# A change to a kernel

A Trainium2 kernel in raw Bass. Each change is traced through the code before it is run; then its result is given, and at the end why.

## The reference

~~~python
import numpy as np
import jax
import jax.numpy as jnp
def _softmax(x, axis=-1):
    return jax.nn.softmax(x, axis=axis)
def _gelu(x):
    return jax.nn.gelu(x, approximate=True)
def _silu(x):
    return jax.nn.silu(x)
def _sigmoid(x):
    return jax.nn.sigmoid(x)
def _layernorm(x, axis=-1, eps=1e-05):
    m = jnp.mean(x, axis=axis, keepdims=True)
    v = jnp.var(x, axis=axis, keepdims=True)
    return (x - m) / jnp.sqrt(v + eps)
def _scatter_add(tgt, idx, src, axis=0):
    return tgt.at[idx].add(src)
def _segment_sum(src, seg, n):
    return jax.ops.segment_sum(src, seg, n)
kernel_name = 'mk_gnn_resnorm_d1_gnn_r32_950bf6'
def setup_inputs(seed: int=0):
    np.random.seed(seed)
    _w = jnp.asarray
    def _rec_inputs():
        import jax
        import jax.numpy as jnp
        _gk = jax.random.key(seed)
        x = -0.000202 + 1 * jax.random.normal(jax.random.fold_in(_gk, 1), (50000, 128), jnp.float32)
        src = jax.random.randint(jax.random.fold_in(_gk, 2), (50000,), 0, 50000, jnp.int32)
        dst = jnp.minimum((50000 * jax.random.uniform(jax.random.fold_in(_gk, 3), (50000,)) ** 2.0).astype(jnp.int32), 49999)
        _o = jnp.argsort(dst, stable=True)
        src = src[_o]
        dst = dst[_o]
        edge_attr_3 = -0.000451519 + 1.00018 * jax.random.normal(jax.random.fold_in(_gk, 12), (50000, 3), jnp.float32)
        edge_weight = jax.random.uniform(jax.random.fold_in(_gk, 13), (50000,), jnp.float32, 0.0, 0.999998)
        return (x, src, dst, edge_attr_3, edge_weight)
    x, src, dst, edge_attr_3, edge_weight = _rec_inputs()
    def _L0_gnn_setup():
        import jax, jax.numpy as jnp
        import numpy as np
        N = 50000
        E = 25000
        MUL = 32
        NB = 8
        R_MAX = 1.0
        AVG = 16.0
        SQ3 = 3.0 ** 0.5
        def _radial_embedding(r):
            x = jnp.clip(r / R_MAX, 0.0, 1.0)
            centers = jnp.arange(NB, dtype=jnp.float32) / (NB - 1)
            sigma = 1.0 / (NB - 1)
            emb = jnp.exp(-0.5 * ((x[:, None] - centers[None, :]) / sigma) ** 2)
            emb = emb * NB ** 0.5 * (r <= R_MAX).astype(jnp.float32)[:, None]
            return emb
        key = jax.random.key(seed)
        k = jax.random.split(key, 12)
        inp = {'node_feats': jax.random.normal(k[0], (N, 4 * MUL), dtype=jnp.float32), 'edge_vec': jax.random.normal(k[1], (E, 3), dtype=jnp.float32), 'edge_length': jax.random.uniform(k[2], (E,), dtype=jnp.float32), 'senders': jax.random.randint(k[3], (E,), 0, N, dtype=jnp.int32), 'receivers': jax.random.randint(k[4], (E,), 0, N, dtype=jnp.int32), 'num_nodes': N, 'W_up0': jax.random.normal(k[5], (MUL, MUL), dtype=jnp.float32), 'W_up1': jax.random.normal(k[6], (MUL, MUL), dtype=jnp.float32), 'mlp_w0': jax.random.normal(k[7], (NB, 64), dtype=jnp.float32) / NB ** 0.5, 'mlp_b0': jnp.zeros((64,), dtype=jnp.float32), 'mlp_w1': jax.random.normal(k[8], (64, 64), dtype=jnp.float32) / 8.0, 'mlp_b1': jnp.zeros((64,), dtype=jnp.float32), 'mlp_w2': jax.random.normal(k[9], (64, 4 * MUL), dtype=jnp.float32) / 8.0, 'mlp_b2': jnp.zeros((4 * MUL,), dtype=jnp.float32), 'W_out0': jax.random.normal(k[10], (2 * MUL, MUL), dtype=jnp.float32), 'W_out1': jax.random.normal(k[11], (2 * MUL, MUL), dtype=jnp.float32)}
        return inp
    _L0_gnn_all = _L0_gnn_setup()
    _L0_gnn_in = {k: v for k, v in _L0_gnn_all.items() if k in ('W_up0', 'W_up1', 'mlp_w0', 'mlp_b0', 'mlp_w1', 'mlp_b1', 'mlp_w2', 'mlp_b2', 'W_out0', 'W_out1')}
    del _L0_gnn_all
    return {'x': x, 'src': src, 'dst': dst, 'edge_attr_3': edge_attr_3, 'edge_weight': edge_weight, 'L0_gnn_W_up0': _L0_gnn_in['W_up0'], 'L0_gnn_W_up1': _L0_gnn_in['W_up1'], 'L0_gnn_mlp_w0': _L0_gnn_in['mlp_w0'], 'L0_gnn_mlp_b0': _L0_gnn_in['mlp_b0'], 'L0_gnn_mlp_w1': _L0_gnn_in['mlp_w1'], 'L0_gnn_mlp_b1': _L0_gnn_in['mlp_b1'], 'L0_gnn_mlp_w2': _L0_gnn_in['mlp_w2'], 'L0_gnn_mlp_b2': _L0_gnn_in['mlp_b2'], 'L0_gnn_W_out0': _L0_gnn_in['W_out0'], 'L0_gnn_W_out1': _L0_gnn_in['W_out1']}
def reference(x, src, dst, edge_attr_3, edge_weight, L0_gnn_W_up0, L0_gnn_W_up1, L0_gnn_mlp_w0, L0_gnn_mlp_b0, L0_gnn_mlp_w1, L0_gnn_mlp_b1, L0_gnn_mlp_w2, L0_gnn_mlp_b2, L0_gnn_W_out0, L0_gnn_W_out1):
    import jax
    import jax.numpy as jnp
    def _L0_gnn_ref(node_feats, edge_vec, edge_length, senders, receivers, num_nodes, W_up0, W_up1, mlp_w0, mlp_b0, mlp_w1, mlp_b1, mlp_w2, mlp_b2, W_out0, W_out1):
        import jax, jax.numpy as jnp
        import numpy as np
        N = 50000
        E = 25000
        MUL = 32
        NB = 8
        R_MAX = 1.0
        AVG = 16.0
        SQ3 = 3.0 ** 0.5
        def _radial_embedding(r):
            x = jnp.clip(r / R_MAX, 0.0, 1.0)
            centers = jnp.arange(NB, dtype=jnp.float32) / (NB - 1)
            sigma = 1.0 / (NB - 1)
            emb = jnp.exp(-0.5 * ((x[:, None] - centers[None, :]) / sigma) ** 2)
            emb = emb * NB ** 0.5 * (r <= R_MAX).astype(jnp.float32)[:, None]
            return emb
        f32 = jnp.float32
        rhat = edge_vec / (jnp.linalg.norm(edge_vec, axis=-1, keepdims=True) + 1e-12)
        Y1 = SQ3 * rhat
        emb = _radial_embedding(edge_length)
        h = jax.nn.silu(emb @ mlp_w0 + mlp_b0)
        h = jax.nn.silu(h @ mlp_w1 + mlp_b1)
        w = (h @ mlp_w2 + mlp_b2).reshape(-1, 4, MUL)
        s = node_feats[:, :MUL]
        v = node_feats[:, MUL:].reshape(-1, MUL, 3)
        xs = s @ W_up0 / f32(MUL) ** 0.5
        xv = jnp.einsum('nmc,mk->nkc', v, W_up1) / f32(MUL) ** 0.5
        ss = xs[senders]
        vv = xv[senders]
        m0 = w[:, 0] * ss
        m1 = w[:, 1][:, :, None] * ss[:, :, None] * Y1[:, None, :]
        m2 = w[:, 2][:, :, None] * vv
        m3 = w[:, 3] * (jnp.einsum('emc,ec->em', vv, Y1) / SQ3)
        mid_s = jnp.concatenate([m0, m3], axis=1)
        mid_v = jnp.concatenate([m1, m2], axis=1)
        msg_s = jax.ops.segment_sum(mid_s, receivers, num_segments=num_nodes)
        msg_v = jax.ops.segment_sum(mid_v, receivers, num_segments=num_nodes)
        out_s = msg_s @ W_out0 / f32(2 * MUL) ** 0.5
        out_v = jnp.einsum('nmc,mk->nkc', msg_v, W_out1) / f32(2 * MUL) ** 0.5
        out = jnp.concatenate([out_s, out_v.reshape(-1, 3 * MUL)], axis=1)
        return out / max(AVG, 1e-08)
    x = _layernorm(x + _L0_gnn_ref(x, edge_attr_3, edge_weight, src, dst, 50000, L0_gnn_W_up0, L0_gnn_W_up1, L0_gnn_mlp_w0, L0_gnn_mlp_b0, L0_gnn_mlp_w1, L0_gnn_mlp_b1, L0_gnn_mlp_w2, L0_gnn_mlp_b2, L0_gnn_W_out0, L0_gnn_W_out1), axis=-1)
    return x
_drawn_inputs = setup_inputs
def setup_inputs(seed=0):
    import zlib
    import numpy as np
    out = dict(_drawn_inputs(seed))
    spreads = {'L0_gnn_mlp_b0': (0.0, 0.8), 'L0_gnn_mlp_b1': (0.0, 0.8), 'L0_gnn_mlp_b2': (0.0, 0.8)}
    factors = {'edge_attr_3': 3.121,
     'edge_weight': 3.14,
     'L0_gnn_W_up0': 3.032,
     'L0_gnn_W_up1': 2.972,
     'L0_gnn_W_out0': 4.398}
    for name, (base, spread) in spreads.items():
        noise = np.random.default_rng([zlib.crc32(name.encode()), seed]).standard_normal(out[name].shape)
        drawn = base * np.exp(spread * noise) if base else spread * noise
        out[name] = jnp.asarray(drawn.astype(out[name].dtype))
    for name, factor in factors.items():
        out[name] = (out[name] * factor).astype(out[name].dtype)
    return out
~~~

## The kernel

This version passes the check below. Parts that the changes do not touch are left out, as marked.

~~~python
from contextlib import ExitStack
import concourse.bass as bass
from concourse import mybir
from concourse.alu_op_type import AluOpType as ALU
F32 = mybir.dt.float32
I32 = mybir.dt.int32
ACT = mybir.ActivationFunctionType
AX_X = mybir.AxisListType.X
P = 128
N = 50000
E = 50000
D = 128
MUL = 32
NB = 8
HID = 64
AVG = 16.0
EPS = 1e-5
G = 4
ROWE = G * P
UNITS = -(-E // ROWE)
FULL = E // ROWE
TILES = UNITS * G
PAIRS = UNITS // 2
AHEAD = 5
ROW = 1
APACE = 8
APART = 2
RING = 8
SRING = 16
SKIPPED = G + 1
FIRST = 10
REST_UNITS = UNITS - FIRST
IN_LOOP = 12
BODY = 16
BODIES = (UNITS - IN_LOOP) // BODY
LAST = IN_LOOP + BODY * BODIES
SP_UNITS = tuple(range(IN_LOOP + 5, UNITS, BODY // 2))
SP_ROWS = 16
ACT_UNITS = tuple(range(IN_LOOP + BODY - 1, LAST, BODY))
ACT_ROWS = (12, 8, 12, 8, 12, 8, 12, 8, 12, 8, 12, 8, 8)
STATS_AFTER = 4
NORM_AFTER = STATS_AFTER + 1
RATE = 3 / 4
FAR = 100.0
DENSE_FROM = 4
SPARE = (G + 1) * P
MIDW = 9 * MUL
ROWS = 13
CHUNK = P * ROWS
STEP = CHUNK - 6
CHUNKS = 30
REST_ROWS = 2
REST = P * REST_ROWS
PIECE = 1250
PIECES = N // PIECE
PIECES_FIRST = 2
ROUNDS = 3
SSTEPS = 5 + 3 * ROUNDS
RSQRT_BITS = float(0x5f3759df)
assert E <= FULL * ROWE + 3 * P and UNITS % 2 == 0 and AHEAD <= FIRST <= SRING and BODY % SRING == BODY % RING == 0 and (FIRST - 2) % G == 0 and FIRST % 16 == 10 % 16 and (UNITS - 2) % G == 0 and UNITS <= P and FULL == UNITS - 1 and FULL >= 96
assert NORM_AFTER > STATS_AFTER and IN_LOOP // 2 > NORM_AFTER and sum(ACT_ROWS) == P and CHUNKS % 2 == 0 and PIECES % 2 == 0 and N % PIECE == 0 and N - CHUNK - (CHUNKS - 1) * STEP in range(REST + 1)
def bass_gnn(nc, x, src, dst, edge_vec, edge_len, W_up0, W_up1, w0, b0, w1, b1, w2, b2, W_out0, W_out1, out):
    acc = nc.dram_tensor("acc", (N + SPARE, D), F32, kind="Internal").ap()
    ctx = ExitStack()
    with ctx:
        def sb(name, shape, dt=F32):
            return ctx.enter_context(nc.sbuf_tensor(name, shape, dt))
        def psum(name, shape):
            return ctx.enter_context(nc.psum_tensor(name, shape, F32))
        def sem(name):
            return ctx.enter_context(nc.semaphore(name))
# ... lines 72 to 92 left out
        def lent(n, slot, at):
            flat_slot = total[0:n, slot, :, :].rearrange("p r d -> p (r d)")
            return flat_slot[:, at * ROWE:(at + 1) * ROWE]
# ... lines 96 to 112 left out
        ID_LISTS = ((sp_ids, SP_UNITS[2:], G - 1, BODY // 2), (act_ids, ACT_UNITS, G - 2, BODY))
# ... lines 114 to 138 left out
        by_row = sb("by_row", [P, 3, D])
# ... lines 140 to 164 left out
        ps_sT = psum("ps_sT", [P, G * P])
# ... lines 166 to 185 left out
        tables = sem("tables")
        dve_pre = sem("dve_pre")
        act_pre = sem("act_pre")
        dump_ready = sem("dump_ready")
        prepared = sem("prepared")
        directions_ready = sem("directions_ready")
        weights = sem("weights")
        zeroed = sem("zeroed")
        index_in = sem("index_in")
        index_first = sem("index_first")
        first_in = sem("first_in")
        first_f32 = sem("first_f32")
        first_ps = sem("first_ps")
        src_in = sem("src_in")
        ids_in = sem("ids_in")
        act_passed = sem("act_passed")
        src_f32 = sem("src_f32")
        src_ps = sem("src_ps")
        backward_ready = sem("backward_ready")
        sender_cleared = sem("sender_cleared")
        pool_passed = sem("pool_passed")
        sp_passed = sem("sp_passed")
        gathered = [[sem(f"gathered{b}_{i}") for i in range(G)] for b in range(2)]
        row_in = [sem(f"row_in{b}") for b in range(3)]
        basis_staged = sem("basis_staged")
        basisT_ps = sem("basisT_ps")
        senderT_ps = sem("senderT_ps")
        dst_ps = sem("dst_ps")
        basisT_ready = sem("basisT_ready")
        senderT_ready = sem("senderT_ready")
        hid0_ps = sem("hid0_ps")
# ... lines 217 to 242 left out
        WEIGHT_DMAS = 1 + 3 + G + 2 + 2 + 4 + 1 + 4
        def flat(to, v, w):
            rows = to[:, :, :].rearrange("r q p -> r (q p)") if w == 1 else to[:, :, :, :].rearrange("r q p c -> r (q p c)")
            return rows, v if w == 1 else v.rearrange("e c -> (e c)")
        def load_rows(engine, rows, values, r0, r1, n, landed):
            engine.dma_start(rows, values[r0 * n:r1 * n].rearrange("(r e) -> r e", r=r1 - r0)).then_inc(landed, 16)
        def load_last(engine, row, values, w, landed, pad):
            n = (E - FULL * ROWE) * w
            engine.dma_start(row[:, 0:n], values[FULL * ROWE * w:E * w].rearrange("(r e) -> r e", r=1)).then_inc(landed, 16)
            if pad:
                engine.dma_start(row[:, n:ROWE * w], values[0:ROWE * w - n].rearrange("(r e) -> r e", r=1)).then_inc(landed, 16)
        def load_main(engine, to, v, w, landed):
            rows, values = flat(to, v, w)
            load_rows(engine, rows[0:96, :], values, 0, 96, ROWE * w, landed)
        def load_end(engine, to, v, w, landed, pad):
            rows, values = flat(to, v, w)
            load_rows(engine, rows[96:FULL, :], values, 96, FULL, ROWE * w, landed)
            load_last(engine, rows[FULL:UNITS, :], values, w, landed, pad)
        def column(v):
            return v.rearrange("(k a) -> k a", a=1)
        def wide(a, axis, n):
            a = a.unsqueeze(axis)
            shape = list(a.shape)
            shape[axis] = n
            return a.broadcast_to(shape)
        def turns(a, w):
            if w == G:
                return a[:, 0:2, :].rearrange("p w (r q) -> p r w q", q=2)
            return a[:, 2:UNITS, :].rearrange("p (j w) r -> p w j r", w=G)[:, w]
        def row_tiles(a, w):
            if w == G:
                return a[:, :, 0:2].rearrange("p (q w) r -> p r w q", w=2)
            return a[:, w, 2:UNITS].rearrange("p (j r) -> p j r", r=G)
        PARTS = (G, 0, 1, 2, 3)
        def slots_done(v, i):
            missing = 2 if v % 2 == SKIPPED // G and i == SKIPPED % G else 0
            return slot_done[v % 2][i], 16 * (v // 2 + 2 - missing)
        LANES = ((SP_UNITS, G - 1, (0, 1)), (ACT_UNITS, G - 2, (2,)))
        def row_slot(u, i):
            for units, slot, buffers in LANES:
                if i == slot and u in units:
                    return buffers[units.index(u) % len(buffers)]
        def fetched(u, i):
            if u < 2:
                return slot_done[u][i], 16
            for units, slot, buffers in LANES:
                if i == slot and u in units:
                    return row_in[row_slot(u, i)], 16 * P * (units.index(u) // len(buffers) + 1)
            skipped = sum(row_slot(v, i) is not None for v in range(u % 2, u, 2))
            return gathered[u % 2][i], 16 * (u // 2 - skipped)
        def fetched_in_body(j, k, i):
            to, count_first = fetched(IN_LOOP + k, i)
            count_next = fetched(IN_LOOP + BODY + k, i)[1]
            return to, count_first + (count_next - count_first) * j
        def ids_of(u, i):
            return src_raw[UNITS - 3 - (u - 2) // G * G - i:UNITS - 2 - (u - 2) // G * G - i, (u - 2) % G, :]
        def single_rows(engine, kind, u, i, ids, a, n):
            _, ids = nc.values_load_multi_w_load_instructions(
                ids[:, a:a + n], engines=(kind,),
                min_val=0, max_val=N - 1, skip_runtime_bounds_check_because="src names rows of x")
            for p in range(n):
                engine.dma_start(by_row[a + p:a + p + 1, row_slot(u, i), :], x[bass.ds(ids[p], 1), :]
                                 ).then_inc(row_in[row_slot(u, i)], 16)
        @block.sync
        def _(sp):
            rows, values = flat(src_first, src, 1)
            load_last(sp, rows[FIRST - 1:FIRST, :], values, 1, first_in, pad=True)
            sp.wait_ge(first_in, 16 * 3)
            load_main(sp, dst_raw, dst, 1, edges_in)
            load_main(sp, vec_raw, edge_vec, 3, edges_in)
            load_end(sp, vec_raw, edge_vec, 3, edges_in, pad=True)
            sp.wait_ge(cleared, 1)
            load_end(sp, dst_raw, dst, 1, edges_in, pad=False)
            sp.wait_ge(zeroed, 1)
            sp.dma_start(acc[N:N + SPARE, :].rearrange("(p k) d -> p k d", p=P), zeros[:, :, :]).then_inc(spare_rows, 16)
            def copy(h, b, waits=True):
                if waits:
                    sp.wait_ge(acc_init[b], 16 * h)
                    sp.sem_inc(sp_passed, 1)
                rows = bass.ds(N - PIECE - (2 * h + b) * PIECE, PIECE)
                to, of = (a[rows, :].rearrange("n d -> (n d)").rearrange("(p f) -> p f", p=P) for a in (acc, x))
                sp.dma_start(to, of).then_inc(acc_init[b], 16)
            for k in range(PIECES_FIRST):
                copy(k // 2, k % 2, waits=k >= 2)
# ... lines 327 to 346 left out
            def load_ids():
                sp.wait_ge(scatter_tables, 1)
                for ids, units, i, apart in ID_LISTS:
                    row = UNITS - 3 - (units[0] - 2) // G * G - i - apart * (len(units) - 1)
                    column0 = (units[0] - 2) % G * P
                    rows = src[0:apart * len(units) * ROWE].rearrange("(t r e) -> t r e", r=apart, e=ROWE)
                    sp.dma_start(ids, rows[:, row:row + 1, column0:column0 + P].rearrange("t r e -> r t e")
                                 ).then_inc(ids_in, 16)
            sp.wait_ge(src_in, 16)
            for h in range(PIECES_FIRST // 2, PIECES // 2):
                for b in range(2):
                    copy(h, b)
                if 2 <= h < 2 + 2 * P // SP_ROWS:
                    u = SP_UNITS[(h - 2) * SP_ROWS // P]
                    single_rows(sp, mybir.EngineType.SP, u, G - 1, ids_of(u, G - 1), (h - 2) * SP_ROWS % P, SP_ROWS)
                if h == 2 + P // SP_ROWS:
                    load_ids()
            for b in range(2):
                sp.wait_ge(acc_init[b], 16 * (PIECES // 2))
            sp.wait_ge(tables, 1)
            def load(h, b):
                c = 2 * h + b
                sp.wait_ge(stats_ready, c + 1)
                sp.wait_ge(normed_ready, c + 1)
                sp.dma_start(total[:, bass.ds(2 * (h % 2) + b, 1), :, :].rearrange("p b r d -> p (b r d)"),
                             acc[bass.ds(N - CHUNK - c * STEP, CHUNK), :].rearrange("(p r) d -> p (r d)", p=P)
                             ).then_inc(total_in[b], 16)
            def landed(j):
                for i in range(G):
                    missing = 32 if i == SKIPPED % G else 0
                    if not isinstance(j, int) or 16 * j + 32 > missing:
                        sp.wait_ge(slot_done[1][i], 16 * j + 32 - missing)
            def store(h, b):
                c = 2 * h + b
                sp.wait_ge(normed_ready, c + 5)
                sp.wait_ge(stored[1 - b], 16 * h + 16 + 16 * b)
                sp.sem_inc(sp_passed, 1)
                sp.dma_start(out[bass.ds(N - CHUNK - c * STEP, CHUNK), :].rearrange("(p r) d -> p (r d)", p=P),
                             normed[:, b, :, :].rearrange("p r d -> p (r d)")).then_inc(stored[b], 16)
            def orders_of(at):
                order = sp.value_load(dense_orders[0:1, bass.ds(at, 1)], min_val=0, max_val=2 * CHUNKS - 2)
                return [(order // 4, b, (order // 2 if b else order) % 2) for b in range(2)]
            def rows_of(first, j, step):
                if step == 0:
                    sp.wait_ge(senderT_ps, first + BODY * j - BODY + 1)
                    sp.sem_inc(sp_passed, 1)
                at = SP_UNITS[2:].index(first) + BODY // (BODY // 2) * j
                ids = sp_ids[:, bass.ds(len(SP_UNITS) - 3 - at, 1), :].rearrange("p t e -> p (t e)")
                single_rows(sp, mybir.EngineType.SP, first, G - 1, ids, SP_ROWS * step, SP_ROWS)
            def pair(j, rows=None):
                if not isinstance(j, int) or j < PAIRS - 1:
                    for h, b, now in orders_of(j + 1):
                        with sp.If(now):
                            store(h, b)
                if rows is not None:
                    rows_of(*rows)
                for h, b, now in orders_of(j + NORM_AFTER):
                    with sp.If(now):
                        landed(j)
                        load(h, b)
                if rows is not None:
                    rows_of(rows[0], rows[1], rows[2] + 1)
            half_body = P // SP_ROWS // 2
            sp.wait_ge(ids_in, 16 * len(ID_LISTS))
            for j in range(IN_LOOP // 2):
                pair(j)
            with sp.Fori(0, BODIES - 1) as j:
                for m in range(BODY // 2):
                    first = SP_UNITS[2 + m // half_body]
                    pair(IN_LOOP // 2 + BODY // 2 * j + m, (first, j, 2 * (m % half_body)))
            for j in range(LAST // 2 - BODY // 2, PAIRS):
                m = j - (LAST // 2 - BODY // 2)
                pair(j, (SP_UNITS[-1], 0, 2 * m) if m < half_body else None)
            done = sp.value_load(done_count[0:1, 0:1], min_val=0, max_val=CHUNKS)
            half = sp.value_load(done_half[0:1, 0:1], min_val=0, max_val=CHUNKS // 2 - 1)
            with sp.If(done % 2):
                landed(PAIRS - 1)
                load(half, 1)
            with sp.If(CHUNKS // 2 - (done + 1) // 2):
# ... lines 426 to 437 left out
        def _(pool):
# ... lines 439 to 449 left out
            for k in range(NB):
                pool.memset(minus_k[:, k:k + 1], float(-k))
            pool.memset(ident[:, :], 0.0)
            pool.iota(by_index[:, :], [[1, PAIRS]], base=0, channel_multiplier=0,
# ... lines 454 to 460 left out
            def landed(n):
                return slots_done(n // G, n % G)
            def gather(u, i):
                n = G * u + i
                if n == SKIPPED or row_slot(u, i) is not None:
                    return
                back = u - 2 if row_slot(u - 2, i) is None else u - 4
                if back >= 0 and G * back + i != SKIPPED:
                    pool.wait_ge(*fetched(back, i))
                pool.indirect_dma_start(sender[:, u % SRING, i, :], None, x,
                                        bass.IndirectOffsetOnAxis(ap=index[:, u, 0, i:i + 1], axis=0)
                                        ).then_inc(fetched(u, i)[0], 16)
            def order_of(v):
                return pool.value_load(scatter_orders[0:1, v:v + 1], min_val=2, max_val=2 * PIECES - 1)
            def begin_scatters(v, order):
                pool.wait_ge(acc_init[0], 16 * (order // 4) + 16)
                pool.wait_ge(acc_init[1], 16 * ((order + 2) // 4))
                pool.wait_ge(rows_ready, v + 1)
                pool.wait_ge(msg_ready, v + 1)
            def scatter(v, i, meets):
# ... lines 481 to 484 left out
                for of in (n - far, n - far - 1) if n - 1 == SKIPPED else (n - far,):
                    if of >= 0 and of != SKIPPED:
                        pool.wait_ge(*landed(of))
                for of in range(n - far + 1, n) if i == 0 or n - 1 == SKIPPED else (n - 1,):
                    if of >= 0 and of != SKIPPED:
# ... lines 490 to 496 left out
            for u in range(AHEAD):
                for i in range(G):
                    n = G * u + i
                    of = n - APART
                    if n >= APACE and of != SKIPPED:
                        pool.wait_ge(*fetched(of // G, of % G))
                    gather(u, i)
            pool.wait_ge(index_in, 1)
# ... lines 505 to 519 left out
        def _(pe):
# ... lines 521 to 549 left out
            pe.wait_ge(loaded, 16 * WEIGHT_DMAS)
            def turn(u, k, j=None):
                b = k % 2
                pe.wait_ge(basis_staged, u + 1)
# ... lines 554 to 575 left out
            def hidden0(u, k):
                b = k % 2
                pe.wait_ge(basisT_ready, u + 1)
                for q in range(2):
                    mm = pe.matmul(ps_hid[:, q, :], mlp0[:, q, :], basisT[:, b, :], start=True, stop=True)
                mm.then_inc(hid0_ps, 1)
            def hidden1(u, k):
                pe.wait_ge(hid0_ready, u + 1)
                pe.matmul(ps_hid[:, 2:4, :], mlp1[:, :], hid0[:, k % 2, :], start=True, stop=True
                          ).then_inc(hid1_ps, 1)
            def project_up(u, k):
                b = k % 2
                pe.wait_ge(senderT_ready, u + 1)
                if k >= 1:
                    pe.wait_ge(up_used, u)
                for i in range(G):
                    mm = pe.matmul(ps_up[:, i, :], senderT[:, b, P * i:P * (i + 1)], up[:, :], start=True, stop=True)
                mm.then_inc(up_ps, 1)
            def radial(u, k):
                b = k % 2
                pe.wait_ge(hid1_ready, u + 1)
                for i in range(G):
                    mm = pe.matmul(ps_wts[:, i, :], hid1[:, b, P * (i // 2):P * (i // 2 + 1)], mlp2[:, i % 2, :],
                                   start=True, stop=True)
                mm.then_inc(wts_ps, 1)
            def sums(v, k, r):
                b = k % 2
                if r == 0:
                    pe.wait_ge(mid_ready, v + 1)
                if k >= 1:
                    pe.wait_ge(sum_ready[r], v)
                for i in range(2):
                    for h in range(2):
                        mm = pe.matmul(ps_sum[r][:, i, h, :], mid[:, b, 2 * r + i, P * h:P * (h + 1)],
                                       same[:, b, 2 * r + i, :], start=True, stop=True)
                mm.then_inc(sum_ps[r], 1)
            def project_out(v, k):
                b = k % 2
                if k >= 1:
                    pe.wait_ge(msg_ready, v)
                for i in range(G):
                    if i % 2 == 0:
                        pe.wait_ge(sum_ready[i // 2], v + 1)
                    for h in range(2):
                        mm = pe.matmul(ps_msg[:, i, 2 * MUL * h:2 * MUL * (h + 1)], sumT[:, b, i, h, :],
                                       outw[:, h, :], start=True, stop=True)
                mm.then_inc(msg_ps, 1)
            def unit(u, k, following=True, tail=False, j=None):
                if not tail:
                    hidden0(u, k)
                    project_up(u, k)
                if k >= 1:
                    sums(u - 1, k - 1, 0)
                if not tail:
                    hidden1(u, k)
                if k >= 1:
                    sums(u - 1, k - 1, 1)
                if not tail:
                    radial(u, k)
                if following and not tail:
                    turn(u + 1, k + 1, j)
                if k >= 1:
                    project_out(u - 1, k - 1)
# ... lines 639 to 648 left out
        def _(act):
# ... lines 650 to 684 left out
            def stage(u, k):
                b = k % 2
                act.copy(basis[:, b, :].rearrange("p (i k) -> p i k", k=NB), basis_all[:, bass.ds(u * G, G), :])
                act.copy(dst_now[:, b, :], dst_all[:, bass.ds(u, 1), :].rearrange("p v i -> p (v i)")
                         ).then_inc(basis_staged, 1)
            def sums_out(v, k, r):
                b = k % 2
                act.wait_ge(sum_ps[r], v + 1)
                act.copy(sumT[:, b, 2 * r:2 * r + 2, :, :], ps_sum[r][:, :, :, :]).then_inc(sum_ready[r], 1)
            def msg_out(v, k):
                b = k % 2
                act.wait_ge(msg_ps, v + 1)
                if k >= RING:
                    for i in range(G):
                        missing = 32 if b == SKIPPED // G and i == SKIPPED % G else 0
                        if not isinstance(v, int) or 8 * (v - b) - 8 * RING + 32 > missing:
                            act.wait_ge(slot_done[b][i], 8 * (v - b) - 8 * RING + 32 - missing)
                act.copy(msg[:, k % RING, :, 0:MUL], ps_msg[:, :, 0:MUL])
                act.copy(msg[:, k % RING, :, MUL:D].rearrange("p i (k c) -> p i c k", c=3),
                         ps_msg[:, :, MUL:D].rearrange("p i (c k) -> p i c k", c=3)).then_inc(msg_ready, 1)
            def turned(u, k, stage_next=True):
                b = k % 2
                act.wait_ge(basisT_ps, u + 1)
                act.copy(basisT[:, b, :], ps_hid[0:G * NB, 2, :]).then_inc(basisT_ready, 1)
                act.wait_ge(senderT_ps, u + 1)
                act.copy(senderT[:, b, :], ps_sT[:, :]).then_inc(senderT_ready, 1)
                if stage_next:
                    stage(u + 2, k)
            def silu0(u, k):
                act.wait_ge(hid0_ps, u + 1)
                act.activation(hid0[:, k % 2, :], ps_hid[:, 0:2, :].rearrange("p q e -> p (q e)"), ACT.Silu,
                               bias=bias0[:, :]).then_inc(hid0_ready, 1)
            def unit(u, k, tail=False, meanwhile=None, body=None):
                b = k % 2
                if not tail:
                    silu0(u, k)
                if k >= 1:
                    sums_out(u - 1, k - 1, 0)
                if not tail:
                    act.wait_ge(hid1_ps, u + 1)
                    act.activation(hid1[:, b, :], ps_hid[:, 2:4, :].rearrange("p q e -> p (q e)"), ACT.Silu,
                                   bias=bias1[:, :]).then_inc(hid1_ready, 1)
                if k >= 1:
                    sums_out(u - 1, k - 1, 1)
                if meanwhile is not None:
                    meanwhile()
                if not tail and not (isinstance(u, int) and u + 1 >= UNITS):
                    turned(u + 1, k + 1, stage_next=not isinstance(u, int) or u + 3 < UNITS)
                if body is not None and k - IN_LOOP < len(ACT_ROWS):
                    rows_of(body, k - IN_LOOP)
                if k >= 1:
                    msg_out(u - 1, k - 1)
            def rows_of(j, step):
                if step == 0:
                    act.wait_ge(senderT_ps, ACT_UNITS[0] + BODY * j - BODY + 1)
                    act.sem_inc(act_passed, 1)
                ids = act_ids[:, bass.ds(len(ACT_UNITS) - 1 - j, 1), :].rearrange("p t e -> p (t e)")
                single_rows(act, mybir.EngineType.Activation, ACT_UNITS[0], G - 2, ids, sum(ACT_ROWS[:step]), ACT_ROWS[step])
            act.wait_ge(prepared, 3)
            act.wait_ge(act_pre, 2)
            act.sem_inc(stats_ready, 2)
            act.sem_inc(normed_ready, 4)
            def normalise(h, b, part, rows=ROWS, store=False):
                c = 2 * h + b
                if part == 0:
                    act.wait_ge(shift_ready, c + 1)
                    act.wait_ge(stored[b], 16 * h + 16)
                quarter = bass.ds(2 * (h % 2) + b, 1)
                half = (rows + 1) // 2
                for r in (range(half, rows) if part else range(half)):
                    mm = act.activation(normed[:, b, r, :],
                                        total[:, quarter, r, :].rearrange("p b d -> p (b d)"), ACT.Identity,
                                        scale=rstd[:, b, r:r + 1], bias=shift[:, b, r:r + 1])
# ... lines 758 to 763 left out
                act.wait_ge(stored[1 - b], 16 * h + 16 + 16 * b)
                to = out[bass.ds(N - CHUNK - c * STEP, CHUNK) if rows == ROWS else slice(0, REST), :]
                act.dma_start(to.rearrange("(p r) d -> p (r d)", p=P),
                              normed[:, b, 0:rows, :].rearrange("p r d -> p (r d)")).then_inc(stored[b], 16)
            def pair(j, k, body=None):
                order = act.value_load(dense_orders[0:1, bass.ds(j, 1)], min_val=0, max_val=2 * CHUNKS - 2)
                for part in range(2):
                    def dense():
                        for b in range(2):
                            with act.If((order // 2 if b else order) % 2):
                                normalise(order // 4, b, part)
                    unit(2 * j + part, k + part, meanwhile=dense, body=body)
            stage(0, 0)
            stage(1, 1)
            turned(0, 0)
            for u in range(IN_LOOP):
                unit(u, u)
            act.wait_ge(tables, 1)
            act.wait_ge(ids_in, 16 * len(ID_LISTS))
            with act.Fori(0, BODIES) as j:
                for m in range(BODY // 2):
                    pair(IN_LOOP // 2 + BODY // 2 * j + m, IN_LOOP + 2 * m, j)
            for j in range(LAST // 2, PAIRS):
                pair(j, 2 * j)
            unit(UNITS, UNITS, tail=True)
            done = act.value_load(done_count[0:1, 2:3], min_val=0, max_val=CHUNKS)
            half = act.value_load(done_half[0:1, 2:3], min_val=0, max_val=CHUNKS // 2 - 1)
            with act.If(done % 2):
                for part in range(2):
                    normalise(half, 1, part, store=True)
            with act.If(CHUNKS // 2 - (done + 1) // 2):
                with act.Fori((done + 1) // 2, CHUNKS // 2) as h:
                    for b in range(2):
                        for part in range(2):
# ... lines 798 to 801 left out
        def _(dve):
# ... lines 803 to 817 left out
            for a in least:
                dve.memset(a[:, :], float(N))
            dve.wait_ge(src_ps, 1)
            for w in range(G):
# ... lines 822 to 834 left out
            for w in PARTS:
                dve.tensor_scalar(turns(low[:, :, :], w), row_tiles(ps_high[0:1, :, :], w), -1.0, float(N - 1),
                                  ALU.mult, ALU.add)
                mm = dve.tensor_scalar(turns(high[:, :, :], w), row_tiles(ps_low[0:1, :, :], w), -1.0, float(N - 1),
                                       ALU.mult, ALU.add)
            mm.then_inc(prepared, 1)
# ... lines 841 to 854 left out
            def directions():
                dve.wait_ge(act_pre, 3)
                dve.tensor_scalar(norm[:, :], norm[:, :], 1e-12, None, ALU.add).then_inc(dve_pre, 1)
                dve.wait_ge(dve_pre, 6)
                dve.reciprocal(norm[:, :], norm[:, :]).then_inc(dve_pre, 1)
                dve.wait_ge(dve_pre, 7)
                dve.tensor_tensor(vec_all[:, :, :], vec_all[:, :, :], wide(norm[:, :], 2, 3), ALU.mult
                                  ).then_inc(directions_ready, 1)
                dve.wait_ge(directions_ready, 1)
            steps = [0]
            def link(ins):
                steps[0] += 1
                ins.then_inc(table_step, 1)
                dve.wait_ge(table_step, steps[0])
            def make_scatter_orders():
                lo, hi = (a[:, :, :].rearrange("p v i -> p (v i)") for a in (low, high))
                spans = [(apart, apart if apart < 3 else 2 * G) for apart in range(1, 4)]
                for apart, first in spans:
                    dve.tensor_tensor(meet[:, apart - 1, first:TILES], hi[:, first - apart:TILES - apart],
                                      lo[:, first:TILES], ALU.is_ge)
                    mm = dve.tensor_tensor(meet_too[:, apart - 1, first:TILES], hi[:, first:TILES],
                                           lo[:, first - apart:TILES - apart], ALU.is_ge)
                link(mm)
                for apart, first in spans:
                    mm = dve.tensor_tensor(meet[:, apart - 1, first:TILES], meet[:, apart - 1, first:TILES],
                                           meet_too[:, apart - 1, first:TILES], ALU.mult)
                link(mm)
                for apart in (1, 2):
                    link(dve.tensor_tensor(meet[:, 0, :], meet[:, 0, :], meet[:, apart, :], ALU.max))
                link(dve.tensor_reduce(meet_unit[:, :], meet[:, 0, :].rearrange("p (v i) -> p v i", i=G), AX_X, ALU.max))
                link(dve.tensor_reduce(pieces[:, :], high[:, :, :], AX_X, ALU.max))
                link(dve.tensor_scalar(piece_int[:, :], pieces[:, :], -(PIECE - 1) / 2, 1.0 / PIECE, ALU.add, ALU.mult))
                link(dve.tensor_copy(pieces[:, :], piece_int[:, :]))
                link(dve.tensor_scalar(pieces[:, :], pieces[:, :], 1.0, float(PIECES - 1), ALU.max, ALU.min))
                dve.scalar_tensor_tensor(out=scatter_orders[:, :], in0=pieces[:, :], scalar=2.0, in1=meet_unit[:, :],
                                         op0=ALU.mult, op1=ALU.add).then_inc(scatter_tables, 1)
            def make_dense_orders():
                link(dve.tensor_reduce(least[0][:, 0:UNITS], low[:, :, :], AX_X, ALU.min))
                link(dve.tensor_copy(least[1][:, 0:UNITS], least[0][:, 1:UNITS + 1]))
                now, reach = 1, 1
                link(dve.tensor_scalar(least[0][:, 0:UNITS], least[1][:, 0:UNITS], float(N), None, ALU.min))
                now = 0
                while reach < UNITS:
                    link(dve.tensor_tensor(least[1 - now][:, 0:UNITS], least[now][:, 0:UNITS],
                                           least[now][:, reach:UNITS + reach], ALU.min))
                    now, reach = 1 - now, 2 * reach
                by_pair = least[now][:, 0:UNITS].rearrange("p (j b) -> p j b", b=2)[:, :, 1]
                link(dve.tensor_scalar(final_int[:, :], by_pair, -(STEP - 1) / 2 - (CHUNK - STEP), 1.0 / STEP, ALU.add, ALU.mult))
                link(dve.tensor_copy(rising[:, :], final_int[:, :]))
                link(dve.tensor_scalar(rising[:, :], rising[:, :], float(CHUNKS), 0.0, ALU.min, ALU.max))
                link(dve.memset(rising[:, 0:DENSE_FROM], 0.0))
                link(dve.scalar_tensor_tensor(out=least[0][:, P:P + PAIRS], in0=by_index[:, :], scalar=-RATE,
                                              in1=rising[:, :], op0=ALU.mult, op1=ALU.add))
                now, reach = 0, 1
                while reach < PAIRS:
                    link(dve.tensor_tensor(least[1 - now][:, P:P + PAIRS], least[now][:, P:P + PAIRS],
                                           least[now][:, P - reach:P + PAIRS - reach], ALU.min))
                    now, reach = 1 - now, 2 * reach
                link(dve.scalar_tensor_tensor(out=least[now][:, P:P + PAIRS], in0=by_index[:, :], scalar=RATE,
                                              in1=least[now][:, P:P + PAIRS], op0=ALU.mult, op1=ALU.add))
                link(dve.tensor_scalar(final_int[:, :], least[now][:, P:P + PAIRS], -0.4, None, ALU.add))
                link(dve.tensor_copy(final[:, 1:1 + PAIRS], final_int[:, :]))
                for k, after in enumerate((0, STATS_AFTER, NORM_AFTER)):
                    done = final[:, PAIRS - after:PAIRS - after + 1]
                    dve.tensor_copy(done_count[:, k:k + 1], done)
                    link(dve.tensor_scalar(done_odd[:, k:k + 1], done, float(CHUNKS - 1), None, ALU.min))
                    dve.tensor_scalar(done_half[:, k:k + 1], done_odd[:, k:k + 1], -0.5, 0.5, ALU.add, ALU.mult)
                link(dve.tensor_tensor(fresh[:, :], final[:, 1:1 + PAIRS], final[:, 0:PAIRS], ALU.subtract))
                link(dve.tensor_scalar(rising[:, :], final[:, 1:1 + PAIRS], -1.0, 0.0, ALU.add, ALU.max))
                link(dve.tensor_scalar(final_int[:, :], rising[:, :], -0.5, 0.5, ALU.add, ALU.mult))
                link(dve.tensor_copy(half_chunk[:, :], final_int[:, :]))
                link(dve.scalar_tensor_tensor(out=rising[:, :], in0=half_chunk[:, :], scalar=-2.0, in1=rising[:, :],
                                              op0=ALU.mult, op1=ALU.add))
                link(dve.scalar_tensor_tensor(out=fresh[:, :], in0=rising[:, :], scalar=1.0, in1=fresh[:, :],
                                              op0=ALU.add, op1=ALU.mult))
                dve.scalar_tensor_tensor(out=dense_orders[:, NORM_AFTER:NORM_AFTER + PAIRS], in0=half_chunk[:, :],
                                         scalar=4.0, in1=fresh[:, :], op0=ALU.mult, op1=ALU.add).then_inc(tables, 1)
                dve.wait_ge(tables, 1)
            make_scatter_orders()
            dve.wait_ge(loaded, 16 * WEIGHT_DMAS)
            def equal_receivers(u, k):
                b = k % 2
                dst_col = dst_all[:, bass.ds(u, 1), :].rearrange("p v i -> p (v i)")
                dve.wait_ge(dst_ps, u + 1)
                if k >= 2:
                    dve.wait_ge(sum_ps[1], u - 1)
                dve.tensor_tensor(same[:, b, :, :], ps_dst[:, :, :], wide(dst_col, 2, P), ALU.is_equal
                                  ).then_inc(same_ready, 1)
                dve.wait_ge(same_ready, u + 1)
                for i in range(G):
                    mm = dve.tensor_tensor_reduce(junk[:, b, i, :], same[:, b, i, :], earlier[:, :], 1.0, 0.0,
                                                  ALU.mult, ALU.add, count[:, b, i:i + 1])
                mm.then_inc(counted, 1)
            def receiver_rows(u, k, step):
                b = k % 2
                if step == 0:
                    dve.wait_ge(counted, u + 1)
                    dve.scalar_tensor_tensor(out=rowf[:, b, :], in0=count[:, b, :], scalar=1.0,
                                             in1=gap_all[:, bass.ds(u, 1), :].rearrange("p v i -> p (v i)"),
                                             op0=ALU.min, op1=ALU.mult).then_inc(rowf_ready, 1)
                else:
                    dve.wait_ge(rowf_ready, u + 1)
                    dve.tensor_tensor(index[:, bass.ds(u, 1), 1, :].rearrange("p s i -> p (s i)"),
                                      rowf[:, b, :], dst_all[:, bass.ds(u, 1), :].rearrange("p v i -> p (v i)"),
                                      ALU.add).then_inc(rows_ready, 1)
            def products(u, k):
                b = k % 2
                y = vec_all[:, bass.ds(u * G, G), :]
                w, md = wts[:, b, :, :], mid[:, b, :, :]
                s, v = ps_up[:, :, 0:MUL], ps_up[:, :, MUL:D].rearrange("p i (c k) -> p i c k", c=3)
# ... lines 965 to 987 left out
            def unit(u, k, following=True):
                products(u, k)
                if following:
                    equal_receivers(u + 1, k + 1)
            def moments(h, b, rows=ROWS):
                c = 2 * h + b
                quarter = bass.ds(2 * (h % 2) + b, 1)
                dve.wait_ge(total_in[b], 16 * h + 16)
                for r in range(rows):
                    mm = dve.bn_stats(stats[:, r, :], total[:, quarter, r, :].rearrange("p b d -> p (b d)"))
                mm.then_inc(stats_ready, 1)
            def statistics(h, b, rows=ROWS):
# ... lines 1000 to 1002 left out
                rs, sh = (a[:, b, 0:rows] for a in (rstd, shift))
                step = SSTEPS * c
                dve.wait_ge(stats_ready, c + 3)
                dve.tensor_tensor(mn, st[:, :, 1], st[:, :, 4], ALU.add)
                dve.tensor_tensor(vr, st[:, :, 2], st[:, :, 5], ALU.add)
                dve.tensor_tensor(hg, st[:, :, 1], st[:, :, 4], ALU.subtract).then_inc(stat_step, 1)
                dve.wait_ge(stat_step, step + 1)
                dve.scalar_tensor_tensor(out=gs, in0=hg, scalar=0.25, in1=hg, op0=ALU.mult, op1=ALU.mult)
                dve.tensor_scalar(vr, vr, 1.0 / D, EPS, ALU.mult, ALU.add).then_inc(stat_step, 1)
                dve.wait_ge(stat_step, step + 2)
                dve.tensor_tensor(vr, vr, gs, ALU.add).then_inc(stat_step, 1)
                dve.wait_ge(stat_step, step + 3)
                dve.tensor_scalar(bt, vr.bitcast(I32), 1, None, ALU.logical_shift_right).then_inc(stat_step, 1)
                dve.wait_ge(stat_step, step + 4)
                dve.wait_ge(normed_ready, c + 3)
                dve.tensor_scalar(rs.bitcast(I32), bt, -1.0, RSQRT_BITS, ALU.mult, ALU.add).then_inc(stat_step, 1)
                for k in range(ROUNDS):
                    dve.wait_ge(stat_step, step + 5 + 3 * k)
                    dve.tensor_tensor(gs, rs, rs, ALU.mult).then_inc(stat_step, 1)
                    dve.wait_ge(stat_step, step + 6 + 3 * k)
                    dve.scalar_tensor_tensor(out=gs, in0=gs, scalar=-0.5, in1=vr, op0=ALU.mult, op1=ALU.mult
                                             ).then_inc(stat_step, 1)
                    dve.wait_ge(stat_step, step + 7 + 3 * k)
                    dve.scalar_tensor_tensor(out=rs, in0=gs, scalar=1.5, in1=rs, op0=ALU.add, op1=ALU.mult
                                             ).then_inc(stat_step, 1)
                dve.wait_ge(stat_step, step + SSTEPS)
                dve.scalar_tensor_tensor(out=sh, in0=mn, scalar=-0.5, in1=rs, op0=ALU.mult, op1=ALU.mult
                                         ).then_inc(shift_ready, 1)
            def pair(j, k, last=False):
                order = dve.value_load(dense_orders[0:1, bass.ds(j + NORM_AFTER - STATS_AFTER, 1)], min_val=0,
                                       max_val=2 * CHUNKS - 2)
                for part in range(2):
                    unit(2 * j + part, k + part, following=part == 0 or not last)
                    for b in range(2):
                        with dve.If((order // 2 if b else order) % 2):
                            (statistics if part else moments)(order // 4, b)
            directions()
            equal_receivers(0, 0)
            unit(0, 0)
            unit(1, 1)
            make_dense_orders()
            with dve.Fori(1, PAIRS - 1) as j:
                pair(j, 4)
            pair(PAIRS - 1, UNITS - 2, last=True)
            done = dve.value_load(done_count[0:1, 1:2], min_val=0, max_val=CHUNKS)
            half = dve.value_load(done_half[0:1, 1:2], min_val=0, max_val=CHUNKS // 2 - 1)
            with dve.If(done % 2):
                moments(half, 1)
                statistics(half, 1)
            with dve.If(CHUNKS // 2 - (done + 1) // 2):
                with dve.Fori((done + 1) // 2, CHUNKS // 2) as h:
                    for b in range(2):
                        moments(h, b)
                        statistics(h, b)
            moments(CHUNKS // 2, 0, REST_ROWS)
            statistics(CHUNKS // 2, 0, REST_ROWS)
_INS = ['x', 'src', 'dst', 'edge_attr_3', 'edge_weight', 'L0_gnn_W_up0', 'L0_gnn_W_up1', 'L0_gnn_mlp_w0',
        'L0_gnn_mlp_b0', 'L0_gnn_mlp_w1', 'L0_gnn_mlp_b1', 'L0_gnn_mlp_w2', 'L0_gnn_mlp_b2', 'L0_gnn_W_out0',
        'L0_gnn_W_out1']
def kernel(**inputs):
    import numpy as _np
    import concourse.bacc as _bacc
    from concourse import mybir as _mybir
    from concourse.bass_utils import run_bass_kernel_spmd as _run
    nc = _bacc.Bacc("TRN2", target_bir_lowering=False, num_devices=1)
    arrays, args = {}, []
    for name in _INS:
        a = _np.ascontiguousarray(inputs[name])
        arrays[f"in_{name}_dram"] = a
        args.append(nc.dram_tensor(f"in_{name}_dram", a.shape, _mybir.dt.from_np(a.dtype), kind="ExternalInput").ap())
    args.append(nc.dram_tensor("out_0_dram", (N, D), F32, kind="ExternalOutput").ap())
# ... lines 1074 to 1077 left out
~~~

## The check

Each version is built for the chip and then run in the instruction-level simulator with its race detector on. The run must end, and the outputs must be finite and agree with the reference within bounds. A version can fail by a data race, a semaphore race, a deadlock, NaN or inf, wrong values, a read of memory that it has not written, or a refusal by the build. The simulator fills memory that was never written with NaN and refuses most reads of bytes that still belong to an earlier tile.

## Change 1, to the kernel above

~~~diff
--- before.py
+++ after.py
@@ -4,6 +4,7 @@
 from concourse.alu_op_type import AluOpType as ALU
 F32 = mybir.dt.float32
 I32 = mybir.dt.int32
+U8 = mybir.dt.uint8
 ACT = mybir.ActivationFunctionType
 AX_X = mybir.AxisListType.X
 P = 128
@@ -36,6 +37,7 @@
 LAST = IN_LOOP + BODY * BODIES
 SP_UNITS = tuple(range(IN_LOOP + 5, UNITS, BODY // 2))
 SP_ROWS = 16
+ROW_BYTES = D * 4
 ACT_UNITS = tuple(range(IN_LOOP + BODY - 1, LAST, BODY))
 ACT_ROWS = (12, 8, 12, 8, 12, 8, 12, 8, 12, 8, 12, 8, 8)
 STATS_AFTER = 4
@@ -198,6 +200,7 @@
         first_ps = sem("first_ps")
         src_in = sem("src_in")
         ids_in = sem("ids_in")
+        ids_scaled = sem("ids_scaled")
         act_passed = sem("act_passed")
         src_f32 = sem("src_f32")
         src_ps = sem("src_ps")
@@ -296,12 +299,21 @@
             return to, count_first + (count_next - count_first) * j
         def ids_of(u, i):
             return src_raw[UNITS - 3 - (u - 2) // G * G - i:UNITS - 2 - (u - 2) // G * G - i, (u - 2) % G, :]
+        x_bytes = x.rearrange("n d -> (n d)").bitcast(U8)
         def single_rows(engine, kind, u, i, ids, a, n):
             _, ids = nc.values_load_multi_w_load_instructions(
                 ids[:, a:a + n], engines=(kind,),
                 min_val=0, max_val=N - 1, skip_runtime_bounds_check_because="src names rows of x")
             for p in range(n):
                 engine.dma_start(by_row[a + p:a + p + 1, row_slot(u, i), :], x[bass.ds(ids[p], 1), :]
+                                 ).then_inc(row_in[row_slot(u, i)], 16)
+        def rows_at(engine, kind, u, i, starts, a, n):
+            _, starts = nc.values_load_multi_w_load_instructions(
+                starts[:, a:a + n], engines=(kind,),
+                min_val=0, max_val=(N - 1) * ROW_BYTES, skip_runtime_bounds_check_because="src names rows of x")
+            for p in range(n):
+                engine.dma_start(by_row[a + p:a + p + 1, row_slot(u, i), :].bitcast(U8),
+                                 x_bytes[bass.ds(starts[p], ROW_BYTES)].rearrange("(a d) -> a d", a=1)
                                  ).then_inc(row_in[row_slot(u, i)], 16)
         @block.sync
         def _(sp):
@@ -359,7 +371,7 @@
                 if 2 <= h < 2 + 2 * P // SP_ROWS:
                     u = SP_UNITS[(h - 2) * SP_ROWS // P]
                     single_rows(sp, mybir.EngineType.SP, u, G - 1, ids_of(u, G - 1), (h - 2) * SP_ROWS % P, SP_ROWS)
-                if h == 2 + P // SP_ROWS:
+                if h == 1:
                     load_ids()
             for b in range(2):
                 sp.wait_ge(acc_init[b], 16 * (PIECES // 2))
@@ -392,7 +404,7 @@
                     sp.sem_inc(sp_passed, 1)
                 at = SP_UNITS[2:].index(first) + BODY // (BODY // 2) * j
                 ids = sp_ids[:, bass.ds(len(SP_UNITS) - 3 - at, 1), :].rearrange("p t e -> p (t e)")
-                single_rows(sp, mybir.EngineType.SP, first, G - 1, ids, SP_ROWS * step, SP_ROWS)
+                rows_at(sp, mybir.EngineType.SP, first, G - 1, ids, SP_ROWS * step, SP_ROWS)
             def pair(j, rows=None):
                 if not isinstance(j, int) or j < PAIRS - 1:
                     for h, b, now in orders_of(j + 1):
@@ -407,7 +419,7 @@
                 if rows is not None:
                     rows_of(rows[0], rows[1], rows[2] + 1)
             half_body = P // SP_ROWS // 2
-            sp.wait_ge(ids_in, 16 * len(ID_LISTS))
+            sp.wait_ge(ids_scaled, len(ID_LISTS))
             for j in range(IN_LOOP // 2):
                 pair(j)
             with sp.Fori(0, BODIES - 1) as j:
@@ -739,7 +751,7 @@
                     act.wait_ge(senderT_ps, ACT_UNITS[0] + BODY * j - BODY + 1)
                     act.sem_inc(act_passed, 1)
                 ids = act_ids[:, bass.ds(len(ACT_UNITS) - 1 - j, 1), :].rearrange("p t e -> p (t e)")
-                single_rows(act, mybir.EngineType.Activation, ACT_UNITS[0], G - 2, ids, sum(ACT_ROWS[:step]), ACT_ROWS[step])
+                rows_at(act, mybir.EngineType.Activation, ACT_UNITS[0], G - 2, ids, sum(ACT_ROWS[:step]), ACT_ROWS[step])
             act.wait_ge(prepared, 3)
             act.wait_ge(act_pre, 2)
             act.sem_inc(stats_ready, 2)
@@ -779,7 +791,7 @@
             for u in range(IN_LOOP):
                 unit(u, u)
             act.wait_ge(tables, 1)
-            act.wait_ge(ids_in, 16 * len(ID_LISTS))
+            act.wait_ge(ids_scaled, len(ID_LISTS))
             with act.Fori(0, BODIES) as j:
                 for m in range(BODY // 2):
                     pair(IN_LOOP // 2 + BODY // 2 * j + m, IN_LOOP + 2 * m, j)
@@ -932,6 +944,10 @@
                 dve.wait_ge(tables, 1)
             make_scatter_orders()
             dve.wait_ge(loaded, 16 * WEIGHT_DMAS)
+            def scale_ids():
+                dve.wait_ge(ids_in, 16 * len(ID_LISTS))
+                for ids, units, i, apart in ID_LISTS:
+                    dve.tensor_scalar(ids, ids, float(ROW_BYTES), None, ALU.mult).then_inc(ids_scaled, 1)
             def equal_receivers(u, k):
                 b = k % 2
                 dst_col = dst_all[:, bass.ds(u, 1), :].rearrange("p v i -> p (v i)")
@@ -1040,6 +1056,7 @@
             equal_receivers(0, 0)
             unit(0, 0)
             unit(1, 1)
+            scale_ids()
             make_dense_orders()
             with dve.Fori(1, PAIRS - 1) as j:
                 pair(j, 4)
~~~

### Trace

1. The diff, hunk by hunk.
- `U8` and `ROW_BYTES = 512` are added.
- `ids_scaled` is a new semaphore.
- `x_bytes` is a flat byte view of `x`. `rows_at` loads byte starts and copies 512 bytes into `by_row[a+p, slot, :]`, with `row_in` +16 per row.
- `load_ids()` moves from `h == 10` to `h == 1`.
- SP `rows_of` and ACT `rows_of` call `rows_at` in place of `single_rows`.
- SP and ACT wait for `ids_scaled` 2 in place of `ids_in` 32.
- DVE gains `scale_ids`: it waits for `ids_in` 32 and multiplies `sp_ids` and `act_ids` by 512 in place, with one increment each. It is called between `unit(1, 1)` and `make_dense_orders()`.

2. Range and exactness of the scaled ids. The largest id is 49999, and 49999 * 512 = 25,599,488, which is above 2^24 = 16,777,216. Does the product lose bits? The Trainium skill's VectorE page says that the engine computes in fp32 and that integers are exact only below 2^24 in general. Here the input is below 2^16 and the factor is 2^9, so the product has at most 16 significant bits and is exact in fp32. The conversion back to int32 has nothing to round and fits in 31 bits. The values are right.

3. Byte addresses. `x_bytes` has 50000 * 512 = 25,600,000 elements. The slice `bass.ds(starts[p], ROW_BYTES)` with id 0 covers bytes 0..511. Id 25000 starts at 12,800,000, which is row 25000. Id 49999 covers 25,599,488..25,599,999, the last byte of `x`. `max_val=(N - 1) * ROW_BYTES` gives the same bound. No access leaves `x`.

4. Shapes of the new DMA. `by_row[a+p:a+p+1, slot, :]` is [1,128] fp32 with 128 contiguous elements. As bytes it is [1,512], and the source after `"(a d) -> a d", a=1` is [1,512]. Both sides are U8, so there is no cast, which HWDGE would not allow; the issuers are SP and ACT. Byte elements have no alignment rule to break. The `bitcast` calls printed before keep the element size (`vr.bitcast(I32)`), and these change it from 4 to 1. Both innermost runs are contiguous, so the view is well defined; that the builder widens the last dimension is not shown. A rearrange after a dynamic slice already appears in `store`.

5. Semaphore of the row copies. The completion total remains 16 per row. For SP unit 28 (`SP_UNITS[2:]` starts 33, since `SP_UNITS` starts 17, 25, 33), one unit posts 128 * 16 = 2048 on its buffer. `fetched` expects `16 * P * (index // 2 + 1)`: index 2 gives 4096. The unit named first in this step should read 33, and its count agrees. For ACT, `sum(ACT_ROWS)` is 128, again 2048 per unit. Nothing in the count moves.

6. Are all ids scaled that are read as byte starts, and only those? `single_rows` survives at `h` 2..17, reading `ids_of(u, G - 1)` out of `src_raw` for units 17 and 25. `scale_ids` writes only the tensors of `ID_LISTS`. `rows_of` on SP reads `sp_ids`, and on ACT `act_ids`. Each list gets one multiply, outside every loop, so no double scaling arises. The lines that allocate the two lists are left out, so aliasing with `src_raw` cannot be read off; the original already overwrites these buffers by DMA at `h == 10`, while unit 25 rows are fetched up to `h == 17`, so such an alias would already break them.

7. Could the earlier DMA at `h == 1` overwrite bytes still in use? `load_ids` still begins with `sp.wait_ge(scatter_tables, 1)`. Between `h == 1` and `h == 10` SP's printed waits are only on `acc_init[b]`, raised in the printed lines by SP's own copies, and `values_load` reads of `src_raw`. These bring no knowledge of another engine's progress. The move removes only time, plus SP's own reads of unit 17's ids and of unit 25's first 16 ids in `src_raw`, separate by step 6. The DMA remains ordered after the DVE's scatter tables.

8. Could the earlier wait form a cycle? SP now stops at `h == 1`, with pieces 0 to 3 issued. The DVE reaches `scatter_tables` through `src_ps`, `prepared` and `table_step`. SP issues the `dst`, vector and last-tile loads before this, and has passed `src_in` 16. `make_scatter_orders` itself waits only on its own links, and no printed wait before it names `acc_init`, `row_in` or `ids_in`. Lines 803-854 of the DVE are partly left out, and the printed ones show no need of a later SP copy. SP therefore resumes and issues the rest.

9. Could `scale_ids` stop the DVE? It follows `unit(1, 1)` and needs 2 * 16 from the DMAs that SP issues after `scatter_tables`, long since given. Units 0 and 1 take rows by `gathered`-type fetches, not `ids`. Pool's scatters may need `acc_init`, which SP supplies without waiting for `ids_scaled`. SP's first wait for `ids_scaled` comes after all copies and after `tables`; the DVE raises `ids_scaled` just before it starts `make_dense_orders`, which raises `tables`. ACT waits for `tables` after its unit 11, then `ids_scaled`. ACT's first units do not depend on that wait. There is no cycle.

10. Ordering of the in-place multiply. Write by DMA: covered by the full 32 on `ids_in`, both DMAs together, so a mixed partial count cannot pass. Multiply: input and output coincide exactly, a plain elementwise in-place form, not the shifted overlap that the VectorE page warns of. Readers: the increments ride on the two `tensor_scalar` instructions, so a total of 2 means both are complete before SP or ACT loads a start. Nothing writes the lists afterwards. The next DVE work, the `least` reductions, touches other names.

11. Full coverage of the bytes multiplied. The DMA fills `ids` as a whole with shape [1, t, 128], t = `len(units)`, so the DVE reads no unwritten word. The operand sits in SBUF with one partition and int32, used like `piece_int`.

12. Weighing. No ordering, count or bound fails. The riskiest new access is the dynamic 512-byte read of `x_bytes`; `max_val=(N - 1) * ROW_BYTES` with the exact multiply closes it, and `wait_ge(ids_scaled, len(ID_LISTS))` orders its starts. The remaining risk is a refusal of the size-changing byte views, or something in the lines left out. The forecast is a pass.

Verdict before the run: it passes the check (chance of passing: 85 in 100).

### Result

The version passed the check. It also gave the right result on a Trainium2 chip.

## Why change 1 passed

A near version produced NaN or inf:

~~~text
NonfiniteError: ps_sT has 45 nan elements, 0.06866455078125%
~~~

From that version to this one (the hunks that bear on the fault; 4 others are left out):

~~~diff
--- before.py
+++ after.py
@@ -298,11 +300,19 @@
         def ids_of(u, i):
             return src_raw[UNITS - 3 - (u - 2) // G * G - i:UNITS - 2 - (u - 2) // G * G - i, (u - 2) % G, :]
+        x_bytes = x.rearrange("n d -> (n d)").bitcast(U8)
         def single_rows(engine, kind, u, i, ids, a, n):
             _, ids = nc.values_load_multi_w_load_instructions(
                 ids[:, a:a + n], engines=(kind,),
-                min_val=0, max_val=(N - 1) * ROWB, skip_runtime_bounds_check_because="src names rows of x")
-            xb = x.rearrange("n d -> (n d)").bitcast(mybir.dt.uint8)
+                min_val=0, max_val=N - 1, skip_runtime_bounds_check_because="src names rows of x")
             for p in range(n):
-                engine.dma_start(by_row[a + p:a + p + 1, row_slot(u, i), :].bitcast(mybir.dt.uint8), xb[bass.ds(ids[p], ROWB)].rearrange("(a d) -> a d", a=1)
+                engine.dma_start(by_row[a + p:a + p + 1, row_slot(u, i), :], x[bass.ds(ids[p], 1), :]
+                                 ).then_inc(row_in[row_slot(u, i)], 16)
+        def rows_at(engine, kind, u, i, starts, a, n):
+            _, starts = nc.values_load_multi_w_load_instructions(
+                starts[:, a:a + n], engines=(kind,),
+                min_val=0, max_val=(N - 1) * ROW_BYTES, skip_runtime_bounds_check_because="src names rows of x")
+            for p in range(n):
+                engine.dma_start(by_row[a + p:a + p + 1, row_slot(u, i), :].bitcast(U8),
+                                 x_bytes[bass.ds(starts[p], ROW_BYTES)].rearrange("(a d) -> a d", a=1)
                                  ).then_inc(row_in[row_slot(u, i)], 16)
         @block.sync
@@ -395,5 +405,5 @@
                 at = SP_UNITS[2:].index(first) + BODY // (BODY // 2) * j
                 ids = sp_ids[:, bass.ds(len(SP_UNITS) - 3 - at, 1), :].rearrange("p t e -> p (t e)")
-                single_rows(sp, mybir.EngineType.SP, first, G - 1, ids, SP_ROWS * step, SP_ROWS)
+                rows_at(sp, mybir.EngineType.SP, first, G - 1, ids, SP_ROWS * step, SP_ROWS)
             def pair(j, rows=None):
                 if not isinstance(j, int) or j < PAIRS - 1:
@@ -410,5 +420,5 @@
                     rows_of(rows[0], rows[1], rows[2] + 1)
             half_body = P // SP_ROWS // 2
-            sp.wait_ge(ids_in, 16 * len(ID_LISTS))
+            sp.wait_ge(ids_scaled, len(ID_LISTS))
             for j in range(IN_LOOP // 2):
                 pair(j)
@@ -742,5 +752,5 @@
                     act.sem_inc(act_passed, 1)
                 ids = act_ids[:, bass.ds(len(ACT_UNITS) - 1 - j, 1), :].rearrange("p t e -> p (t e)")
-                single_rows(act, mybir.EngineType.Activation, ACT_UNITS[0], G - 2, ids, sum(ACT_ROWS[:step]), ACT_ROWS[step])
+                rows_at(act, mybir.EngineType.Activation, ACT_UNITS[0], G - 2, ids, sum(ACT_ROWS[:step]), ACT_ROWS[step])
             act.wait_ge(prepared, 3)
             act.wait_ge(act_pre, 2)
@@ -782,5 +792,5 @@
                 unit(u, u)
             act.wait_ge(tables, 1)
-            act.wait_ge(ids_in, 16 * len(ID_LISTS))
+            act.wait_ge(ids_scaled, len(ID_LISTS))
             with act.Fori(0, BODIES) as j:
                 for m in range(BODY // 2):
@@ -935,4 +945,8 @@
             make_scatter_orders()
             dve.wait_ge(loaded, 16 * WEIGHT_DMAS)
+            def scale_ids():
+                dve.wait_ge(ids_in, 16 * len(ID_LISTS))
+                for ids, units, i, apart in ID_LISTS:
+                    dve.tensor_scalar(ids, ids, float(ROW_BYTES), None, ALU.mult).then_inc(ids_scaled, 1)
             def equal_receivers(u, k):
                 b = k % 2
@@ -1043,4 +1057,5 @@
             unit(0, 0)
             unit(1, 1)
+            scale_ids()
             make_dense_orders()
             with dve.Fori(1, PAIRS - 1) as j:
~~~

The change could most easily have broken on what a register means. `x_bytes[bass.ds(starts[p], ROW_BYTES)]` takes a byte start, while the lists hold row numbers. `scale_ids` multiplies both lists by 512, and SP and ACT wait for `ids_scaled` 2. Ids still read raw from `src_raw` go through `single_rows`, which indexes `x` by row. The product is exact: 49999 * 512 = 25,599,488 exceeds 2^24, but has at most 16 significant bits. That follows from the sizes in the code and the VectorE page's fp32 compute.

The near version gave `single_rows` the byte view and left every id unscaled: `xb[bass.ds(ids[p], ROWB)]`. An id of 17 then started at byte 17. All reads fell in the first 49999 + 512 bytes of `x`, in bounds, so nothing was refused. Three ids in four start off a 4-byte boundary, so bytes of two floats join into one word and a mantissa byte can stand as the exponent; all ones there is NaN.

The message fits: `ps_sT` is 128 x 512 = 65,536 elements, and 45 of them is 0.0687%. One 128 x 128 tile has about 12,288 misaligned words, of which 1 in 256 is 48. The message does not name the unit; likely it is an early SP unit, as `ids_of` feeds 17 and 25.

The trace in hindsight. The forecast was right; steps 6 and 10 decide it, with steps 2 and 3 for the values.

Step 5, "SP unit 28": `SP_UNITS` is 17, 25, 33 and on; the step corrects this itself.

Step 7, "separate by step 6": step 6 argued from unit 25 rows fetched after `h == 10`. Unit 17 rows are read at `h` 2 to 9, formerly before `load_ids()` and now after it, so step 6 does not cover them.

Step 9, "`gathered`-type fetches": for units 0 and 1 `fetched` returns `slot_done[u][i], 16`.

Steps 6, 7, 8 and 11 rest partly on left-out allocations or DVE lines. The pass settles those doubts and step 4's doubt about the size-changing byte view.

To carry over. When a DMA's dynamic start changes from a row index to a byte offset, follow each id list that reaches it and check that it is scaled exactly once, exactly in the engine's arithmetic, with the reader waiting for the scaling; an unscaled start can stay in bounds.
